# A change to a kernel

A Trainium2 kernel in raw Bass. Each change is traced through the code before it is run; then its result is given, and at the end why.

## The inputs

From the reference program:

~~~python
kernel_name = 'mk_adaln_ffn_d2_seqx_r4_058f0b'
~~~

The reference program's inputs, by name, type and shape:

~~~text
x: float32 [32, 64, 1024]
itok_B_0_7: int32 [32]
itok_B_78_3631: int32 [32]
L0_cond_W: float32 [1024, 1024]
L0_cond_Wr: float32 [8, 1024]
L0_cond_A: float32 [8, 16, 1024]
L0_cond_B: float32 [8, 1024, 16]
L0_ffn_Wq: float32 [64, 1024]
L0_ffn_Wr: float32 [48, 64]
L0_ffn_aux_keys: float32 [256, 64]
L0_ffn_aux_values: float32 [256, 1024]
L0_ffn_Wvd: float32 [64, 1024]
L0_ffn_Wvu: float32 [1024, 64]
L0_ffn_Wu1: float32 [256, 1024]
L0_ffn_bu1: float32 [256]
L0_ffn_Wu2: float32 [1, 256]
L0_ffn_bu2: float32 [1]
L0_ffn_gate_w1: float32 []
L0_ffn_gate_bias: float32 []
L0_ffn_log_rel: float32 [256]
L1_cond_log_dt: float32 [64]
L1_cond_C: float32 [64, 64, 2]
L1_cond_log_A_real: float32 [64, 64]
L1_cond_A_imag: float32 [64, 64]
L1_cond_D: float32 [64]
L1_ffn_c1_w: float32 [16, 1024]
L1_ffn_c2_w: float32 [3584, 16]
L1_ffn_w1: float32 [3584, 1024]
L1_ffn_w2t: float32 [3584, 1024]
~~~

## The kernel

This version passes the check below. Parts that the changes do not touch are left out, as marked.

~~~python
from contextlib import ExitStack
import numpy as np
import concourse.bass as bass
from concourse import mybir
F32 = mybir.dt.float32
F16 = mybir.dt.float16
I32 = mybir.dt.int32
ALU = mybir.AluOpType
ACT = mybir.ActivationFunctionType
AX_X = mybir.AxisListType.X
P = 128
B, H, L = 32, 64, 1024
TOK = B * H
KT = L // P
GT = 512
NG = TOK // GT
TPG = GT // P
BPT = P // H
HPG = H // NG
NE, RK = 8, 16
BOT, RD, NS = 64, 48, 256
UH = 256
SN = 64
TA, TB = 32, 32
# ... lines 25 to 30 left out
PAIR = 2 * P
STEP = 2
NT = TOK // P
SPC = NT // STEP
ST = STEP * P
# ... lines 36 to 39 left out
S_W = 64.0
S_R = 16.0
TWO_PI = 6.283185
LN2_HI, LN2_LO = 0.693359375, -2.12194440e-4
MAGIC = 12582912.0
# ... lines 45 to 50 stand in the diff
    c[:, C_TA:C_TA + TA] = TB * np.arange(TA)[::-1]
    c[:, C_POS:C_POS + KT] = np.arange(KT)[None] * P + np.arange(P)[::-1, None]
    c[:, C_EXP:C_EXP + NE] = np.arange(NE)
    c[:SN, C_PHA] = 0.25
    c[SN:, C_PHB] = 0.25
    c[:SN, C_SGN] = 1.0
    c[SN:, C_SGN] = -1.0
    c[:, C_ONE] = 1.0
    c[64, C_E64] = 1.0
    c[:, C_ID:] = np.eye(P)
    return c
class Arena:
    def __init__(self, region, words):
        self.region, self.words, self.at = region, words, 0
    def take(self, shape, dt=F32, parts=P):
        n = int(np.prod(shape))
        words = n if dt != F16 else (n + 1) // 2
        words = (words + 7) // 8 * 8
        ap = self.region[0:parts, self.at:self.at + words]
        if dt != F32:
            ap = ap.bitcast(dt)
        ap = ap[:, 0:n]
        self.at += words
        assert self.at <= self.words, (self.at, self.words)
        if len(shape) == 2:
            ap = ap.rearrange("p (a b) -> p a b", a=shape[0])
# ... lines 77 to 84 stand in the diff
        OUT = ctx.enter_context(nc.sbuf_tensor("OUT", [P, KT, TOK], F32))
        XF = ctx.enter_context(nc.sbuf_tensor("XF", [P, KT * TOK], F32))
        WORDS = 20440
        AR = ctx.enter_context(nc.sbuf_tensor("AR", [P, WORDS], F32))
        PS = ctx.enter_context(nc.psum_tensor("PS", [P, 8, 512], F32))
        PSH = PS[:, :, :].bitcast(F16)
        kp = [nc.dram_tensor(n, (H, KROWS), F16).ap() for n in ("taps_hi", "taps_lo")]
        xr = Arena(XF, KT * TOK)
        Wsp = [xr.take([KT, L], F16) for _ in range(2)]
        xsp = [xr.take([KT, GT], F16) for _ in range(2)]
        hsp = [xr.take([KT, GT], F16) for _ in range(2)]
        assert xr.at == KT * TOK
# ... lines 97 to 103 stand in the diff
        z_at = a.at - 2 * L
        z_all = AR[:, z_at:z_at + TOK]
# ... lines 106 to 115 left out
        ones = sq[:, 0:P]
# ... lines 117 to 123 left out
        MK = a.take([2 * NS])
        AV = a.take([2, 2 * BOT])
        SA = a.take([2 * NS])
# ... lines 127 to 134 stand in the diff
        seall = a.take([TOK // P])
        nm = a.take([2])
        v8 = a.take([8])
# ... lines 138 to 146 stand in the diff
        c = Arena(AR, WORDS)
        c.at = u1_at
        wvu32 = c.take([L])
# ... lines 150 to 159 stand in the diff
        w2r = [f.take([RING, L], F16) for _ in range(2)]
        m_at = f.at
# ... lines 162 to 173 left out
        f2.at = w2_at
        toep = [[f2.take([L], F16) for _ in range(2)] for _ in range(4)]
        c1s = [f2.take([KT, C1R], F16) for _ in range(2)]
        id32 = f2.take([P])
        len_i = f2.take([B], I32)
        len_f = f2.take([B])
        posF = f2.take([KT])
        nkf = f2.take([2, NT])
        f2.at = m_at
        y32 = f2.take([2, KT * 2 * B])
        f2.at = mk_at
        ymask = f2.take([KT, 2 * B])
        s_x = sem("x_loaded")
        s_xp = [sem(f"x_piece{i}_loaded") for i in range(KT // 2)]
        s_stage = [sem(f"stage{i}_loaded") for i in range(4)]
# ... lines 189 to 194 stand in the diff
        s_prev = sem("prep_evacuated")
        s_lg = sem("logits_ready")
# ... lines 197 to 206 left out
        s_hev = sem("h0_in_sbuf")
# ... lines 208 to 210 left out
        s_sq = sem("h0_squares_summed")
# ... lines 212 to 218 left out
        s_e = sem("attention_exp_done")
        s_st = sem("token_sums_ready")
        s_str = sem("token_sums_read")
# ... lines 222 to 228 left out
        s_kst = sem("taps_stored")
# ... lines 230 to 234 left out
        s_var = sem("variance_ready")
        s_lv = sem("log_variance_ready")
        s_lvs = sem("log_variance_sums_ready")
# ... lines 238 to 246 left out
        s_eT = sem("attention_turned")
# ... lines 248 to 258 left out
        s_x1 = sem("x1_ready")
        s_uh = sem("x1_hi_made")
        s_ul = sem("x1_lo_made")
        s_lenl = sem("lengths_loaded")
# ... lines 263 to 265 left out
        s_y = sem("y_masked")
# ... lines 267 to 272 left out
        s_a1h = sem("rank_hi_made")
        s_a1l = sem("rank_lo_made")
# ... lines 275 to 280 left out
        s_m = sem("hidden_masked")
        s_mh = sem("hidden_hi_made")
# ... lines 283 to 289 stand in the diff
            (Asp[0], Asp[1], AT.rearrange("(k p) e -> p k e", p=P), [KT, P], S_W),
        ]
        wt = WT.rearrange("(k p) o -> k p o", p=P)
# ... lines 293 to 297 left out
        u1v = Wu1T.rearrange("(k p) e -> p k e", p=P)
        pieces += [(U1[0][:, 4 * i:4 * i + 4, :], U1[1][:, 4 * i:4 * i + 4, :], u1v[:, 4 * i:4 * i + 4, :], [4, UH], 1.0)
                   for i in range(2)]
        NPC = len(pieces)
        N_A = 2
        XP = KT // 2
        BANK0 = [2, 3, 5, 6, 7, 2, 3, 5]
        WIDE = 5
        def h_bank(o, is_first):
            return BANK0[o] if is_first else 2 + o % 2
        def staged(n, shape):
            s = stage[n % 4][:, 0:int(np.prod(shape))]
            return s.rearrange("p (a b) -> p a b", a=shape[0]) if len(shape) == 2 else s
        def head_of(x, h, n):
            v = x.rearrange("p k (b h) -> p k h b", h=H)
# ... lines 313 to 339 stand in the diff
        def w2_source(it, half):
            return w2[bass.ds(it * P, P), half * 512:half * 512 + 512]
# ... lines 342 to 347 left out
        def chunk_pieces(s, phase, last=False):
# ... lines 349 to 374 left out
        KST_FIRST, KST_GROUP = 32, 32 * HPG
        def tap_rows(i, g, hh):
            src = kp[i][bass.ds(g * HPG + hh, 1), 0:L]
            return bass.AP(tensor=src.tensor, offset=src.offset, ap=[[TB, TA], [1, TB]])
        block = ctx.enter_context(nc.Block())
        @block.sync
        def _(sp):
# ... lines 382 to 390 stand in the diff
                sp.dma_start(staged(n, shape), src).then_inc(s_stage[n % 4], 16)
            sp.wait_ge(s_pz, 2)
            for i in range(2):
                sp.dma_start(kp[i][:, L:KROWS], zpad[0:H, :]).then_inc(s_kst, 16)
            sp.wait_ge(s_pre, 3)
            sp.wait_ge(s_prev, PREV)
            with sp.Fori(0, NG - 1) as g:
                sp.wait_ge(s_xh, XP + g)
                sp.dma_start(OUT[:, :, tok(g + 1)], xv[:, :, tok(g + 1)]).then_inc(s_x, 16)
                sp.wait_ge(s_kc, START + 2 * g + 2)
                for i in range(2):
                    for hh in range(HPG):
                        sp.dma_start(tap_rows(i, g, hh), ksp[i][:, hh, :]).then_inc(s_kst, 16)
            sp.wait_ge(s_kc, START + 2 * NG)
            for i in range(2):
                for hh in range(HPG):
                    sp.dma_start(tap_rows(i, NG - 1, hh), ksp[i][:, hh, :]).then_inc(s_kst, 16)
            sp.wait_ge(s_u, 2 * NG)
            for i in range(2):
# ... lines 410 to 417 stand in the diff
                    src = kp[j][bass.ds(h, 1), 0:L]
                    src = bass.AP(tensor=src.tensor, offset=src.offset, ap=[[1, P], [1, L]])
                    sp.dma_start(toep[i][j], src).then_inc(s_tp[i], 16)
            def piece(n, par, dst, src, first=False):
                if not first:
                    sp.wait_ge(s_fhi, n - 1)
                    sp.wait_ge(s_flo, n - 1)
                sp.dma_start(dst, src).then_inc(s_fst[par], 16)
# ... lines 426 to 436 left out
            def w1_piece(q, par):
                src = w1L[0:1, 0:P, 0:512]
                at = (q // 2) * (P * KT * PAIR) + (2 * (q % 2) + par) * 512
                src = bass.AP(tensor=src.tensor, offset=src.offset + at, ap=[[KT * PAIR, P], [1, 512]])
# ... lines 441 to 463 left out
            for j in range(SPC):
                w = 4 if j < SPC - 1 else 2
                for o in range(0, KT, w):
                    sp.wait_ge(s_oa, START + OP * (SPC * (NC - 1) + j) + (o + w) // 2)
                    sp.dma_start(ov[:, o:o + w, j * ST:j * ST + ST], OUT[:, o:o + w, j * ST:j * ST + ST]).then_inc(s_out, 16)
                    stores += 1
            sp.wait_ge(s_out, 16 * stores)
        @block.tensor
        def _(pe):
            def mm3(dst, lhs, rhs, k, n, more=False):
                (lh, ll), (rh, rl) = lhs, rhs
                pe.matmul(dst, lh, rh, start=(k == 0), stop=False)
# ... lines 476 to 501 stand in the diff
                mm.then_inc(s_z, 1)
            def group(g, is_first=False):
                def x_split(k):
                    if is_first and k % 2 == 0:
                        pe.wait_ge(s_xh, k // 2 + 1)
                        pe.wait_ge(s_xl, k // 2 + 1)
# ... lines 508 to 511 left out
                def lora(o):
                    dst = PS[:, h_bank(o, is_first), :]
# ... lines 514 to 517 left out
                def logits():
                    for t in range(TPG):
                        for k in range(KT):
                            mm = mm3(PS[:, 0, NE * t:NE * t + NE], [x[:, k, t * P:t * P + P] for x in xsp],
                                     [w[:, k, :] for w in Rsp], k, KT)
                    mm.then_inc(s_lg, 1)
                def down(ks=range(KT)):
                    for k in ks:
                        mm = mm3(PS[:, 1, :], [w[:, k, :] for w in Asp], [x[:, k, :] for x in xsp], k, KT)
                    if k == KT - 1:
                        mm.then_inc(s_ha, 1)
                def turn_gates():
                    pe.wait_ge(s_gx, g + 1)
                    for t in range(TPG):
                        mm = pe.transpose(PS[:, 4, t * P:t * P + P], Gx[:, t * P:t * P + P], ident)
                    mm.then_inc(s_gT, 1)
                if is_first:
                    pe.wait_ge(s_shi, N_A)
                    pe.wait_ge(s_slo, N_A)
# ... lines 537 to 548 stand in the diff
                    pe.wait_ge(s_hgh, g + 1)
                    pe.wait_ge(s_hgl, g + 1)
                    for o in range(WIDE):
                        lora(o)
                    for o in range(WIDE, KT):
# ... lines 554 to 560 stand in the diff
                    logits()
                    pe.wait_ge(s_scr, START + TPG * g)
                    down()
                    for o in range(KT):
                        pe.wait_ge(s_hev, START + KT * g + o - 1)
# ... lines 566 to 572 left out
                            lora(0)
                        lora(o)
# ... lines 575 to 581 stand in the diff
                    pe.wait_ge(s_hh, KT * g + k + 1)
                    pe.wait_ge(s_hl, KT * g + k + 1)
                    mm = mm3(PS[0:BOT + 1, 5, :], [w[:, k, :] for w in Qsp], [x[:, k, :] for x in hsp], k, KT)
                mm.then_inc(s_q, 1)
                for n in range(2):
                    for k in range(KT):
                        mm = mm3(PS[:, 6 + n, :], [w[:, k, n * P:n * P + P] for w in U1], [x[:, k, :] for x in hsp], k, KT)
                    mm.then_inc(s_u, 1)
                pe.wait_ge(s_qT, g + 1)
                def scores(t):
                    pe.wait_ge(s_scr, START + TPG * g + t - 1)
# ... lines 593 to 597 left out
                for h in range(HPG):
                    mm = pe.matmul(PS[0:TA, 5, h * TB:h * TB + TB], ph[1][:, h, :], ph[0][:, h, :], start=True, stop=True)
# ... lines 600 to 602 left out
                for t in range(TPG):
# ... lines 604 to 607 left out
                    mm = pe.matmul(PS[:, 6, 8 + t:9 + t], gl[:, 1, c], wu2s[:, 1:2], start=False, stop=True)
                mm.then_inc(s_st, 1)
                scores(2)
                scores(3)
            group(0, is_first=True)
            with pe.Fori(1, NG - 1) as g:
                group(g)
# ... lines 615 to 621 stand in the diff
                pe.wait_ge(s_dg, g + 1)
                pe.matmul(PS[:, g, :], ones, diag[g].rearrange("p t c -> p (t c)"), start=True, stop=True).then_inc(s_gb, 1)
            pe.wait_ge(s_wh, 1)
            pe.wait_ge(s_wl, 1)
            with pe.Fori(0, NG) as g:
# ... lines 627 to 636 stand in the diff
            pe.wait_ge(s_ulp, 3 * KT * NG // 4)
            with pe.Fori(0, H // 8) as q:
# ... lines 639 to 645 stand in the diff
                        dst = bank[:, d:KT, i % 2, :]
                        th, tl = [t[:, (KT - 1 - d) * P:(KT - d) * P] for t in toep[i % 4]]
# ... lines 648 to 650 left out
                        mm = pe.matmul(dst, tl, uh, start=False, stop=(d == KT - 1))
                    mm.then_inc(s_cv, 1)
            pe.wait_ge(s_fhi, N_C1)
            pe.wait_ge(s_flo, N_C1)
            pe.wait_ge(s_yh, START + H // 2)
            pe.wait_ge(s_yl, START + H // 2)
            with pe.Fori(0, NG // 2) as g2:
                for j in range(2):
                    pe.wait_ge(s_a1l, START + 2 * g2)
                    for k in range(KT):
                        mm = mm3(PS[0:C1R, 4 + j, :], [w[:, k, :] for w in c1s],
# ... lines 662 to 665 left out
            def inter(n, s, j, t):
                if not first(n):
                    pe.wait_ge(s_mk, STEP * n + t - 1)
                T = STEP * j + t
                pe.matmul(PS[:, t, :], a1s[:, T * P:T * P + P], c2s[:, bass.ds(s * CI * P, CI * P)],
                          start=True, stop=True).then_inc(s_in, 1)
            def hidden(n, phase, j, t):
                if not first(n):
                    pe.wait_ge(s_m, STEP * n + t - 1)
                T, (a_, b_) = STEP * j + t, W1_SLOTS[phase]
                dst = PS[:, 2 + t, :]
                def operands(k):
                    if isinstance(k, int):
                        y = [x[:, k, T * P:T * P + P] for x in fsp]
                        return y, [w[:, a_:b_ + 1:b_ - a_, k, :] for w in w1r]
                    y = [x[:, bass.ds(k, 1), T * P:T * P + P].rearrange("p a b -> p (a b)") for x in fsp]
                    return y, [w[:, a_:b_ + 1:b_ - a_, bass.ds(k, 1), :].rearrange("p s a b -> p s (a b)") for w in w1r]
                (yh, yl), (wh, wl) = operands(0)
                pe.matmul(dst, yh, wh, start=True, stop=False)
                pe.matmul(dst, yh, wl, start=False, stop=False)
                with pe.Fori(1, tiles[T]) as k:
                    (kh, kl), (vh, vl) = operands(k)
                    pe.matmul(dst, kh, vh, start=False, stop=False)
                    pe.matmul(dst, kh, vl, start=False, stop=False)
                    pe.matmul(dst, kl, vh, start=False, stop=False)
                pe.matmul(dst, yl, wh, start=False, stop=True).then_inc(s_g1, 1)
            def turn(n, t):
                pe.wait_ge(s_mh, STEP * n + t + 1)
                pe.wait_ge(s_ml, STEP * n + t + 1)
                if not first(n):
                    pe.wait_ge(s_mTs, STEP * n + t - 1)
                for part in range(2):
                    for i in range(CI):
# ... lines 699 to 712 stand in the diff
                for j in range(SPC):
                    n = SPC * s + j
# ... lines 715 to 720 left out
                    pe.wait_ge(s_mTs, STEP * n + STEP)
                    for o in range(KT):
# ... lines 723 to 727 left out
                        dst = PS[:, 6 + o // 2 % 2, (o % 2) * ST:(o % 2) * ST + ST]
                        for k in range(CI):
                            r = (CI * phase + k) % RING
                            mm = mm3(dst, [w[:, r, o * P:o * P + P] for w in w2r], [msp[j % 2][:, part, k, :] for part in range(2)],
# ... lines 732 to 743 left out
                    chunk(s + j, j)
            chunk(NC - 1, (NC - 1) % BODY, last=True)
# ... lines 746 to 778 stand in the diff
                               PS[:, 6, :].rearrange("p (t n c) -> p n t c", t=2, n=2), ACT.Copy).then_inc(s_eTs, 1)
            def reading(g):
                act.wait_ge(s_z, g + 1)
                act.activation(z_all[:, bass.ds(g * GT, GT)], PS[:, 5, :], ACT.Copy).then_inc(s_zc, 1)
            def group(g, is_first=False, last=False):
# ... lines 784 to 786 left out
                act.activation(gTs, PS[:, 4, :], ACT.Copy).then_inc(s_gTs, 1)
                act.wait_ge(s_hg, g + 1)
                act.activation(hgsp[0], hg32, ACT.Copy).then_inc(s_hgh, 1)
                for o in range(KT):
                    act.wait_ge(s_base, KT * g + o + 1)
                    act.wait_ge(s_oadd, START + KT * g + o - 1)
                    act.wait_ge(s_sq, START + 2 * (KT * g + o - 1))
# ... lines 794 to 812 stand in the diff
                act.wait_ge(s_q, g + 1)
                act.activation(qT[0:BOT + 1, :], PS[0:BOT + 1, 5, :], ACT.Copy).then_inc(s_qT, 1)
                for n in range(2):
                    act.wait_ge(s_u, 2 * g + n + 1)
                    act.activation(gl[:, n, :], PS[:, 6 + n, :], ACT.Gelu_apprx_tanh, bias=bu1s[:, n:n + 1]).then_inc(s_gl, 1)
                for t in range(TPG):
                    act.wait_ge(s_t, TPG * g + t + 1)
# ... lines 820 to 825 stand in the diff
            group(NG - 1, last=True)
            for half in range(2):
                turned_memory(NG - 1, half)
# ... lines 829 to 837 stand in the diff
                act.wait_ge(s_zg, g + 1)
                act.activation(zsp[:, bass.ds(g, 1), :].rearrange("p a t -> p (a t)"), z_all[:, bass.ds(g * GT, GT)],
                               ACT.Copy).then_inc(s_zh, 1)
            for g in range(NG):
                high_memory(g)
            with act.Fori(0, NG) as g:
                for o in range(KT):
                    act.wait_ge(s_x1, START + KT * g + o + 1)
                    act.activation(fsp[0][:, o, tok(g)], OUT[:, o, tok(g)], ACT.Copy).then_inc(s_uh, 1)
            act.wait_ge(s_lenl, 48)
# ... lines 848 to 870 left out
            def first_w2(j):
                tile, half = w2_first[j]
# ... lines 873 to 897 left out
            def chunk(s, phase, last=False):
                what = chunk_pieces(s, phase, last)
                def pieces_of(js):
                    for j in js:
# ... lines 902 to 911 left out
                        ring, _, at = what[j]
# ... lines 913 to 931 left out
        def _(dve):
            done = [0]
            def step(ins):
                ins.then_inc(s_dve, 1)
                done[0] += 1
                dve.wait_ge(s_dve, done[0])
            dve.memset(zpad, 0.0).then_inc(s_pz, 1)
            dve.memset(Dall, 0.0).then_inc(s_pz, 1)
            def lo_piece(n):
                hi, lo, _, shape, scale = pieces[n]
                dve.wait_ge(s_shi, n + 1)
# ... lines 943 to 953 stand in the diff
            done[0] = 1
            dve.wait_ge(s_small, 16 * NSM)
# ... lines 956 to 960 left out
            dve.reciprocal(t_[0], t_[0]).then_inc(s_dsm, 1)
# ... lines 962 to 965 left out
            def wide(ap, n):
                return ap.unsqueeze(2).broadcast_to([P, TPG, n])
# ... lines 968 to 973 stand in the diff
                step(dve.scalar_tensor_tensor(out=Lg, in0=PS[:, 0, 0:TPG * NE].rearrange("p (t e) -> p t e", t=TPG),
                                              scalar=1.0 / S_R, in1=b5[:, TPG * g:TPG * g + TPG, :], op0=ALU.mult, op1=ALU.add))
# ... lines 976 to 1007 left out
                if not last:
                    dve.wait_ge(s_xh, XP + g + 1)
                    dve.tensor_tensor(xsp[1], OUT[:, :, tok(g + 1)], xsp[0], ALU.subtract).then_inc(s_xl, 1)
                for t in range(TPG):
                    dve.wait_ge(s_sc, TPG * g + t + 1)
                    dve.tensor_tensor(SA.rearrange("p (a n) -> p a n", a=2), PS[:, 1 + 3 * (t % 2), :].rearrange("p (a n) -> p a n", a=2),
                                      lrel.unsqueeze(1).broadcast_to([P, 2, NS]), ALU.add).then_inc(s_scr, 1)
                    dve.wait_ge(s_scr, START + TPG * g + t + 1)
                    step(dve.max(v8, SA[:, 0:NS]))
                    dve.wait_ge(s_e, START + TPG * g + t)
                    step(dve.match_replace(tm, v8, SA[:, 0:NS], -3.0e38))
# ... lines 1019 to 1027 stand in the diff
                step(dve.scalar_tensor_tensor(out=kf[:, :, TB - 1], in0=Dall[:, bass.ds(g * HPG, HPG)], scalar=S_W,
                                              in1=kf[:, :, TB - 1], op0=ALU.mult, op1=ALU.add))
                dve.tensor_copy(ksp[0], kf).then_inc(s_kc, 1)
                dve.wait_ge(s_kc, START + 2 * g + 1)
# ... lines 1032 to 1046 stand in the diff
            step(dve.tensor_scalar(gate[:, 5, :], gate[:, 2, :], gate[:, 3, 2:3], 0.5, ALU.mult, ALU.mult))
            step(dve.scalar_tensor_tensor(out=gate[:, 5, :], in0=gate[:, 4, :], scalar=2.5, in1=gate[:, 5, :], op0=ALU.mult, op1=ALU.add))
            step(dve.tensor_scalar(gate[:, 5, :], gate[:, 5, :], 0.0, 5.0, ALU.max, ALU.min))
            step(dve.tensor_scalar(gate[:, 6, :], gate[:, 5, :], -0.5, 1.0 / 1.5, ALU.add, ALU.mult))
            dve.tensor_scalar(gate[:, 6, :], gate[:, 6, :], 0.0, 1.0, ALU.max, ALU.min).then_inc(s_un, 1)
# ... lines 1052 to 1054 left out
            dve.wait_ge(s_e, START + NG * TPG)
# ... lines 1056 to 1062 left out
            dve.scalar_tensor_tensor(out=wvu[1][0:BOT, :], in0=wvu32[0:BOT, :], scalar=S_W, in1=wvu[0][0:BOT, :], op0=ALU.mult,
                                     op1=ALU.subtract).then_inc(s_wl, 1)
            for g in range(NG):
# ... lines 1066 to 1070 left out
                dve.wait_ge(s_zg, g + 1)
                dve.tensor_tensor(zsp[BOT:2 * BOT, g, :], z[BOT:2 * BOT, :], zsp[BOT:2 * BOT, g, :], ALU.subtract).then_inc(s_zl, 1)
# ... lines 1073 to 1083 stand in the diff
            for k in range(KT):
                for c in range(2):
# ... lines 1086 to 1131 left out
            def first_w2(j):
                tile, half = w2_first[j]
# ... lines 1134 to 1173 left out
            def chunk(s, phase, last=False):
                what = chunk_pieces(s, phase, last)
                def pieces_of(js):
                    for j in js:
                        if j < len(what):
                            ring, _, at = what[j]
# ... lines 1180 to 1212 left out
        def _(pool):
            done = [0]
            def step(ins):
                ins.then_inc(s_pool, 1)
                done[0] += 1
                pool.wait_ge(s_pool, done[0])
# ... lines 1219 to 1222 left out
            def fraction(out_, a_, tmp):
                ts(tmp, a_, MAGIC, -MAGIC, ALU.add, ALU.add)
                tt(out_, a_, tmp, ALU.subtract)
# ... lines 1226 to 1232 stand in the diff
            ts(r2, k2, -LN2_HI, 0.0, ALU.mult, ALU.add)
            tt(r2, logs, r2, ALU.add)
# ... lines 1235 to 1326 left out
def kernel(**inputs):
# ... lines 1328 to 1333 left out
    bands2 = np.zeros((C1R, INTER), np.float32)
    for i in range(3):
# ... lines 1336 to 1341 stand in the diff
        "WrT": v["L0_cond_Wr"].T,
        "AT": v["L0_cond_A"].reshape(NE * RK, L).T,
# ... lines 1344 to 1347 left out
        "keysT": v["L0_ffn_aux_keys"].T,
        "valuesT": v["L0_ffn_aux_values"].T,
# ... lines 1350 to 1365 stand in the diff
        "w1L": turned(v["L1_ffn_w1"]).reshape(IT // 2, PAIR, KT, P).transpose(0, 3, 2, 1).reshape(IT // 2, P, KT * PAIR),
# ... lines 1367 to 1373 stand in the diff
    for name, a in arrays.items():
        a = np.ascontiguousarray(a)
# ... lines 1376 to 1381 left out
~~~

## The check

Each version is built for the chip and then run in the instruction-level simulator with its race detector on. The run must end, and the outputs must be finite and agree with the reference within bounds. A version can fail by a data race, a semaphore race, a deadlock, NaN or inf, wrong values, a read of memory that it has not written, or a refusal by the build. The simulator fills memory that was never written with NaN and refuses most reads of bytes that still belong to an earlier tile. The race detector takes semaphore waits and drains, with what follows from them, as order. Queue order serves between TensorE's matmuls and transposes, except in the row-tile case below; on another engine it does not order a compute instruction's write after an earlier compute instruction's read, whatever the distance. It also counts as data races, when nothing orders them, two engines on one PSUM bank and 32-partition quadrant, reads included; two matmuls from different row tiles of one tiling mode into one bank and quadrant; and two Pool instructions in which different Q7 cores both read or both write the same 16 partitions, the cores being counted from each operand's start partition. A wait on an engine's compute instruction covers its earlier compute instructions. Most reads of SBUF or PSUM bytes last written under another tensor's name are refused, padding included.

## Change 1, to the kernel above

~~~diff
--- before.py
+++ after.py
@@ -45,6 +45,11 @@
 BIG = 1.0e30
 C_TB, C_TA, C_POS, C_EXP, C_PHA, C_PHB, C_SGN, C_ONE, C_E64, C_ID = 0, 32, 64, 72, 80, 81, 82, 83, 84, 85
 C_N = C_ID + P
+K_REL = C_N
+K_SCAL = K_REL + NS
+K_BU1, K_WU2 = K_SCAL + 3, K_SCAL + 5
+K_MODE = K_WU2 + 2
+K_N = K_MODE + 5 * H
 def shape_constants():
     c = np.zeros((P, C_N), np.float32)
     c[:, C_TB:C_TB + TB] = np.arange(TB)[::-1]
@@ -77,8 +82,8 @@
         elif len(shape) == 3:
             ap = ap.rearrange("p (a b c) -> p a b c", a=shape[0], b=shape[1])
         return ap
-def build(nc, xT, WT, WrT, AT, BT, WqT, Wr, Wr2T, keysT, valuesT, WvdT, WvuT, Wu1T, bu1, Wu2, bu2, gate_w1,
-          gate_bias, log_rel, log_dt, Cri, lar, aim, Dh, c1P, c2T, w1L, w2, ids, lens, consts, out):
+def build(nc, xT, WT, WrT, AT, BT, WqT, Wr, Wr2T, keysT, valuesT, WvdT, WvuT, Wu1T, packed, Dh, c1P, c2T, w1L, w2, ids,
+          lens, out):
     with ExitStack() as ctx:
         def sem(name):
             return ctx.enter_context(nc.semaphore(name))
@@ -97,7 +102,9 @@
         xr = Arena(XF, KT * TOK)
         fsp = [xr.take([KT, TOK], F16) for _ in range(2)]
         a = Arena(AR, WORDS)
-        cst = a.take([C_N])
+        cst = a.take([K_N])
+        lrel = cst[:, K_REL:K_REL + NS]
+        scal, bu1s, wu2s = cst[:, K_SCAL:K_SCAL + 3], cst[:, K_BU1:K_BU1 + 2], cst[:, K_WU2:K_WU2 + 2]
         stage = [a.take([L]) for _ in range(4)]
         e_g = stage[0].rearrange("p (t n) -> p t n", t=TPG)
         eT = stage[1].rearrange("p (n t) -> p n t", n=2)
@@ -127,8 +134,7 @@
         tm = a.take([NS])
         ph = [a.take([HPG, TB]) for _ in range(3)]
         mg = [a.take([HPG, TB]) for _ in range(2)]
-        lrel = a.take([NS])
-        small = a.take([20, SN])
+        small = a.take([15, H])
         gts = a.take([7, TPG * NE])
         gs = a.take([6, TPG])
         st = a.take([3, TOK // P])
@@ -138,9 +144,6 @@
         gate = a.take([12, NT])
         b5 = gate[:, 0:NE, :].rearrange("p a b -> p (a b)").rearrange("p (t e) -> p t e", t=NT)
         zpad = gate[:, NE:12, :].rearrange("p a b -> p (a b)").bitcast(F16)
-        scal = a.take([8])
-        bu1s = a.take([2])
-        wu2s = a.take([2])
         ids_i = tm[:, 0:TOK // P].bitcast(I32)
         ids_f = tm[:, TOK // P:2 * TOK // P]
         Dall = a.take([H], F32, TA)
@@ -150,10 +153,12 @@
         wvu = [c.take([L], F16) for _ in range(2)]
         ident = cst[:, C_ID:C_ID + P]
         diag = [x.rearrange("p (t c) -> p t c", t=TPG) for x in (gl[:, 0, :], gl[:, 1, :], MK, SA)]
-        logs, exps = small[:, 0:2, :], small[:, 2:4, :]
+        modes = cst[:, K_MODE:K_N].rearrange("p (a h) -> p a h", a=5)
+        logs, exps = modes[:, 0:2, :], small[:, 0:2, :]
         dt_s, are_s = exps[:, 0, :], exps[:, 1, :]
-        aim_s, cr_s, ci_s, R_s, th_s, s1_s, s2_s = (small[:, i, :] for i in range(4, 11))
-        t_ = [small[:, 11 + i, :] for i in range(9)]
+        aim_s, cr_s, ci_s = (modes[:, i, :] for i in range(2, 5))
+        R_s, th_s, s1_s, s2_s = (small[:, i, :] for i in range(2, 6))
+        t_ = [small[:, 6 + i, :] for i in range(9)]
         f = Arena(AR, WORDS)
         w1r = [f.take([RING // 2, KT, PAIR], F16) for _ in range(2)]
         w2_at = f.at
@@ -189,6 +194,7 @@
         s_shi = sem("stage_hi_made")
         s_slo = sem("stage_lo_made")
         s_small = sem("small_loaded")
+        s_fold = sem("folded_operands_loaded")
         s_xh = sem("x_hi_made")
         s_xl = sem("x_lo_made")
         s_pre = sem("prep_product")
@@ -283,7 +289,7 @@
         s_ml = sem("hidden_lo_made")
         s_o = sem("ffn_out_ready")
         s_oa = sem("ffn_out_added")
-        START = 2
+        START = 4
         from_start = [s_str, s_scr, s_hev, s_kc, s_gl, s_oadd, s_sq, s_x1, s_y, s_yh, s_yl, s_a1l, s_oa, s_o, s_e]
         pieces = [
             (Rsp[0], Rsp[1], WrT.rearrange("(k p) e -> p k e", p=P), [KT, NE], S_R),
@@ -313,27 +319,19 @@
             return v[:, :, bass.ds(h, n), :] if n > 1 else v[:, :, bass.ds(h, 1), :].rearrange("p k c b -> p k (c b)")
         def tok(g):
             return bass.ds(g * GT, GT)
-        small_loads = [
-            (cst, consts), (bu1s, bu1), (wu2s, Wu2),
-            (scal[:, 0:1], bu2.partition_broadcast(P)), (scal[:, 1:2], gate_w1.partition_broadcast(P)),
-            (scal[:, 2:3], gate_bias.partition_broadcast(P)),
-            (lrel, log_rel.partition_broadcast(P)),
-        ]
         idv = ids.rearrange("(t c) -> c t", c=BPT)
+        small_loads = [(cst, packed), (Dall[TA - 1:TA, :], Dh)]
         small_loads += [(ids_i[H * i:H * i + H, :], idv[i].partition_broadcast(H)) for i in range(BPT)]
-        for half in range(2):
-            r = slice(SN * half, SN * half + SN)
-            small_loads += [(logs[r, 1, :], lar), (aim_s[r, :], aim), (cr_s[r, :], Cri[0]), (ci_s[r, :], Cri[1])]
-        small_loads += [(logs[:, 0, :], log_dt.partition_broadcast(P)), (Dall[TA - 1:TA, :], Dh)]
         vT = OUT[:, :, (NG - 1) * GT:(NG - 1) * GT + NS]
         spare = OUT[:, :, NG * GT - NS:NG * GT]
         fold_keys, fold_rk = spare[0:BOT, 0, :], spare[0:RD, 1, :]
         fold_wr, fold_wr2 = spare[0:RD, 2, 0:BOT], spare[0:BOT, 3, 0:RD]
         vdT = [spare[:, 4 + k // 4, BOT * (k % 4):BOT * (k % 4) + BOT] for k in range(KT)]
+        NSM = len(small_loads)
         small_loads += [(fold_wr, Wr), (fold_wr2, Wr2T), (fold_keys, keysT), (vT, valuesT.rearrange("(k p) n -> p k n", p=P))]
         small_loads += [(spare[:, 4 + i, :].rearrange("p (k e) -> p k e", k=4),
                          WvdT.rearrange("(k p) e -> p k e", p=P)[:, 4 * i:4 * i + 4, :]) for i in range(2)]
-        NSM = len(small_loads)
+        NSF = len(small_loads)
         w1v = w1L.rearrange("t p c -> (t p) c")
         def w1_source(pair, q):
             return w1v[bass.ds(pair * P, P), q * 512:q * 512 + 512]
@@ -382,9 +380,9 @@
             xv = xT.rearrange("(k p) t -> p k t", p=P)
             ov = out.rearrange("(k p) t -> p k t", p=P)
             for n, (hi, lo, src, shape, _) in enumerate(pieces):
-                if N_A <= n < N_A + KT and n % 2 == 0:
-                    k = n - N_A
-                    sp.dma_start(OUT[:, k:k + 2, 0:GT], xv[:, k:k + 2, 0:GT]).then_inc(s_xp[k // 2], 16)
+                if n == N_A:
+                    for k in range(0, KT, 2):
+                        sp.dma_start(OUT[:, k:k + 2, 0:GT], xv[:, k:k + 2, 0:GT]).then_inc(s_xp[k // 2], 16)
                 if n >= 4:
                     sp.wait_ge(s_shi, n - 3)
                     sp.wait_ge(s_slo, n - 3)
@@ -410,8 +408,8 @@
                 sp.dma_start(wvu32[BOT * i:BOT * i + BOT, :], WvuT).then_inc(s_wvu, 16)
             sp.wait_ge(s_aux, KT * NG)
             sp.dma_start(len_i, lens.partition_broadcast(P)).then_inc(s_lenl, 16)
-            sp.dma_start(posF, consts[:, C_POS:C_POS + KT], allow_slow_non_contiguous=True).then_inc(s_lenl, 16)
-            sp.dma_start(id32, consts[:, C_ID:C_ID + P]).then_inc(s_lenl, 16)
+            sp.dma_start(posF, packed[:, C_POS:C_POS + KT], allow_slow_non_contiguous=True).then_inc(s_lenl, 16)
+            sp.dma_start(id32, packed[:, C_ID:C_ID + P], allow_slow_non_contiguous=True).then_inc(s_lenl, 16)
             sp.wait_ge(s_kst, 32 + 32 * HPG * NG)
             def toeplitz(h, i):
                 for j in range(2):
@@ -476,26 +474,28 @@
                 pe.matmul(dst, lh, rl, start=False, stop=False)
                 return pe.matmul(dst, ll, rh, start=False, stop=(k == n - 1 and not more))
             def fold():
-                pe.wait_ge(s_small, 16 * NSM)
+                pe.wait_ge(s_fold, 16 * (NSF - NSM))
                 pe.matmul(PS[0:RD, 4, 0:NS], fold_wr2, fold_keys, start=True, stop=True).then_inc(s_pre, 1)
                 for n in range(2):
                     for k in range(KT):
-                        mm = pe.matmul(PS[:, 1, BOT * n:BOT * n + BOT], vT[:, k, n * P:n * P + P], vdT[k],
+                        mm = pe.matmul(PS[:, 4, NS + BOT * n:NS + BOT * n + BOT], vT[:, k, n * P:n * P + P], vdT[k],
                                        start=(k == 0), stop=(k == KT - 1))
                 mm.then_inc(s_pre, 1)
-                pe.wait_ge(s_prev, 1)
+            def fold_router():
+                pe.wait_ge(s_prev, 4)
                 pe.matmul(PS[0:BOT, 4, 0:NS], fold_wr, fold_rk, start=True, stop=True).then_inc(s_pre, 1)
                 pe.wait_ge(s_prev, PREV)
-            def read_memory(g):
-                for t in range(TPG):
-                    pe.wait_ge(s_e, START + TPG * g + t + 1)
-                    if t == 2:
+            def read_memory(g, part):
+                if part < 2:
+                    pe.wait_ge(s_e, START + TPG * g + 2 * part + 2)
+                    if part:
                         pe.wait_ge(s_eTs, 2 * g + 1)
-                    for n in range(2):
-                        at = ((t % 2) * 2 + n) * P
-                        mm = pe.transpose(PS[:, 6, at:at + P], e_g[:, t, n * P:n * P + P], ident)
-                    if t % 2:
-                        mm.then_inc(s_eT, 1)
+                    for t in range(2 * part, 2 * part + 2):
+                        for n in range(2):
+                            at = ((t % 2) * 2 + n) * P
+                            mm = pe.transpose(PS[:, 6, at:at + P], e_g[:, t, n * P:n * P + P], ident)
+                    mm.then_inc(s_eT, 1)
+                    return
                 pe.wait_ge(s_eTs, 2 * g + 2)
                 for n in range(2):
                     mm = pe.matmul(PS[:, 5, :], AV[:, n, :], eT[:, n, :], start=(n == 0), stop=(n == 1))
@@ -537,12 +537,15 @@
                     for k in range(KT):
                         x_split(k)
                         down([k])
-                        if k == KT - 1:
-                            logits()
+                    logits()
+                    for k in range(KT):
                         pe.wait_ge(s_shi, N_A + k + 1)
                         pe.wait_ge(s_slo, N_A + k + 1)
                         for o in range(WIDE):
                             base(o, [k])
+                        if k == 2:
+                            fold()
+                    fold_router()
                     pe.wait_ge(s_shi, NPC)
                     pe.wait_ge(s_slo, NPC)
                     turn_gates()
@@ -554,7 +557,6 @@
                         pe.wait_ge(s_hev, START + o - WIDE + 1)
                         base(o)
                         lora(o)
-                    fold()
                 else:
                     pe.wait_ge(s_xh, XP + g)
                     pe.wait_ge(s_xl, XP + g)
@@ -575,7 +577,8 @@
                         if o == 2:
                             pe.wait_ge(s_str, START + g)
                             pe.wait_ge(s_kc, START + 2 * g)
-                            read_memory(g - 1)
+                        if 2 <= o < 5:
+                            read_memory(g - 1, o - 2)
                 pe.wait_ge(s_one, 1)
                 pe.wait_ge(s_zc, g)
                 for k in range(KT):
@@ -615,7 +618,8 @@
             group(NG - 1)
             pe.wait_ge(s_str, START + NG)
             pe.wait_ge(s_kc, START + 2 * NG)
-            read_memory(NG - 1)
+            for part in range(3):
+                read_memory(NG - 1, part)
             pe.wait_ge(s_lvs, 1)
             pe.matmul(PS[:, 7, 0:1], ones, gate[:, 3, 0:1], start=True, stop=True).then_inc(s_gsum, 1)
             for g in range(NG):
@@ -627,10 +631,10 @@
                 pe.wait_ge(s_zh, g + 1)
                 pe.wait_ge(s_zl, g + 1)
                 for o in range(KT):
-                    pe.wait_ge(s_x1, START + KT * g + o - 1)
+                    pe.wait_ge(s_x1, START + KT * g + o - 3)
                     z = zsp[:, bass.ds(g, 1), :].rearrange("p a t -> p (a t)")
-                    pe.matmul(PS[:, 6 + o % 2, :], wvu[0][:, o * P:o * P + P], z, start=True, stop=False)
-                    pe.matmul(PS[:, 6 + o % 2, :], wvu[1][0:BOT, o * P:o * P + P], z[0:BOT, :], start=False, stop=True)\
+                    pe.matmul(PS[:, 4 + o % 4, :], wvu[0][:, o * P:o * P + P], z, start=True, stop=False)
+                    pe.matmul(PS[:, 4 + o % 4, :], wvu[1][0:BOT, o * P:o * P + P], z[0:BOT, :], start=False, stop=True)\
                       .then_inc(s_aux, 1)
             pe.wait_ge(s_uh, KT * NG)
             pe.wait_ge(s_ul, KT * NG // 4)
@@ -639,7 +643,7 @@
                 for i in range(8):
                     pair = i // 2
                     if i % 2 == 0:
-                        pe.wait_ge(s_y, START + 4 * q)
+                        pe.wait_ge(s_y, START + 4 * q + pair - 3)
                     pe.wait_ge(s_tp[i % 4], 32 * (2 * q + i // 4 + 1))
                     bank = PS[:, pair, :].rearrange("p (i c b) -> p i c b", i=KT, c=2)
                     for d in range(KT):
@@ -699,14 +703,14 @@
                         at = (part * CI + i) * P
                         mm = pe.transpose(PSH[:, 4 + t, at:at + P], mtok[t][:, part, i * P:i * P + P], idF)
                 mm.then_inc(s_mT, 1)
-            pe.wait_ge(s_a1h, NG)
-            pe.wait_ge(s_a1l, START + NG)
             pe.wait_ge(s_fhi, N_C2)
             pe.wait_ge(s_flo, N_C2)
             for t in range(STEP):
+                hidden(0, 0, 0, t)
+            pe.wait_ge(s_a1h, NG)
+            pe.wait_ge(s_a1l, START + NG)
+            for t in range(STEP):
                 inter(0, 0, 0, t)
-            for t in range(STEP):
-                hidden(0, 0, 0, t)
             for t in range(STEP):
                 turn(0, t)
             def chunk(s, phase, last=False):
@@ -746,33 +750,36 @@
         @block.scalar
         def _(act):
             act.wait_ge(s_pz, 2)
-            for dst, src in small_loads:
+            for dst, src in small_loads[:NSM]:
                 act.dma_start(dst, src, allow_slow_non_contiguous=True).then_inc(s_small, 16)
+            for dst, src in small_loads[NSM:]:
+                act.dma_start(dst, src, allow_slow_non_contiguous=True).then_inc(s_fold, 16)
             def hi_piece(n):
                 hi, _, _, shape, scale = pieces[n]
                 act.wait_ge(s_stage[n % 4], 16 * (n // 4 + 1))
                 act.activation(hi, staged(n, shape), ACT.Copy, scale=scale).then_inc(s_shi, 1)
+            def folded():
+                act.wait_ge(s_pre, 2)
+                act.activation(fold_rk, PS[0:RD, 4, 0:NS], ACT.Copy).then_inc(s_prev, 1)
+                act.activation(MK[0:BOT, NS:2 * NS], fold_keys, ACT.Copy, scale=BOT ** -0.5).then_inc(s_prev, 1)
+                for i in range(2):
+                    act.activation(AV[:, :, BOT * i:BOT * i + BOT], PS[:, 4, NS:NS + 2 * BOT].rearrange("p (n c) -> p n c", n=2),
+                                   ACT.Copy).then_inc(s_prev, 1)
             hi_piece(0)
             hi_piece(1)
             for n in range(N_A, NPC):
-                if n < N_A + KT and n % 2 == 0:
-                    k = n - N_A
-                    act.wait_ge(s_xp[k // 2], 16)
-                    act.activation(xsp[0][:, k:k + 2, :], OUT[:, k:k + 2, 0:GT], ACT.Copy).then_inc(s_xh, 1)
+                if n == N_A:
+                    for k in range(0, KT, 2):
+                        act.wait_ge(s_xp[k // 2], 16)
+                        act.activation(xsp[0][:, k:k + 2, :], OUT[:, k:k + 2, 0:GT], ACT.Copy).then_inc(s_xh, 1)
                 hi_piece(n)
+                if n == N_A + KT - 2:
+                    folded()
             act.wait_ge(s_pool, POOL_HALF)
             act.activation(t_[1], t_[1], ACT.Sin, scale=TWO_PI).then_inc(s_rexp, 1)
             act.activation(t_[2], t_[2], ACT.Sin, scale=TWO_PI / 2).then_inc(s_rexp, 1)
-            def folded():
-                act.wait_ge(s_pre, 1)
-                act.activation(fold_rk, PS[0:RD, 4, 0:NS], ACT.Copy).then_inc(s_prev, 1)
-                act.activation(MK[0:BOT, NS:2 * NS], fold_keys, ACT.Copy, scale=BOT ** -0.5).then_inc(s_prev, 1)
-                act.wait_ge(s_pre, 2)
-                for i in range(2):
-                    act.activation(AV[:, :, BOT * i:BOT * i + BOT], PS[:, 1, 0:2 * BOT].rearrange("p (n c) -> p n c", n=2),
-                                   ACT.Copy).then_inc(s_prev, 1)
-                act.wait_ge(s_pre, 3)
-                act.activation(MK[0:BOT, 0:NS], PS[0:BOT, 4, 0:NS], ACT.Copy, scale=RD ** -0.5).then_inc(s_prev, 1)
+            act.wait_ge(s_pre, 3)
+            act.activation(MK[0:BOT, 0:NS], PS[0:BOT, 4, 0:NS], ACT.Copy, scale=RD ** -0.5).then_inc(s_prev, 1)
             def turned_memory(g, half):
                 act.wait_ge(s_eT, 2 * g + half + 1)
                 act.activation(eT[:, :, half * 2 * P:half * 2 * P + 2 * P].rearrange("p n (t c) -> p n t c", t=2),
@@ -794,19 +801,16 @@
                     act.activation(h32[:, o % 2, :], PS[:, h_bank(o, is_first), :], ACT.Copy, scale=1.0 / S_W).then_inc(s_hev, 1)
                     act.wait_ge(s_hev, START + KT * g + o + 1)
                     act.activation(hsp[0][:, o, :], h32[:, o % 2, :], ACT.Copy).then_inc(s_hh, 1)
-                    if not is_first and o in (1, 2, 3):
-                        if o < 3:
-                            turned_memory(g - 1, o - 1)
-                        else:
-                            reading(g - 1)
+                    if not is_first and o in (2, 3):
+                        turned_memory(g - 1, o - 2)
+                    if not is_first and o == 5:
+                        reading(g - 1)
                     if o == 4:
                         act.wait_ge(s_ph, g + 1)
                         for i in range(3):
                             act.activation(ph[i], ph[i], ACT.Sin, scale=TWO_PI).then_inc(s_phd, 1)
                         for i in range(2):
                             act.activation(mg[i], mg[i], ACT.Exp).then_inc(s_phd, 1)
-                if is_first:
-                    folded()
                 if not last:
                     act.wait_ge(s_x, 16 * g + 16)
                     act.activation(xsp[0], OUT[:, :, tok(g + 1)], ACT.Copy).then_inc(s_xh, 1)
@@ -820,6 +824,10 @@
                     at = bass.ds(TPG * g + t, 1)
                     act.activation(e_g[:, t, :], tm, ACT.Exp, bias=nm[:, t % 2:t % 2 + 1],
                                    accum_out=seall[:, at]).then_inc(s_e, 1)
+                    if t == 1 and last:
+                        act.wait_ge(s_var, 1)
+                        act.activation(gate[:, 2, :], gate[:, 1, :], ACT.Ln, bias=1.0).then_inc(s_lv, 1)
+                        act.activation(gate[:, 4, :], st[:, 2, :], ACT.Sigmoid, bias=scal[:, 0:1]).then_inc(s_lv, 1)
             group(0, is_first=True)
             with act.Fori(1, NG - 1) as g:
                 group(g)
@@ -829,9 +837,6 @@
             reading(NG - 1)
             act.wait_ge(s_wvu, 32)
             act.activation(wvu[0], wvu32, ACT.Copy, scale=S_W).then_inc(s_wh, 1)
-            act.wait_ge(s_var, 1)
-            act.activation(gate[:, 2, :], gate[:, 1, :], ACT.Ln, bias=1.0).then_inc(s_lv, 1)
-            act.activation(gate[:, 4, :], st[:, 2, :], ACT.Sigmoid, bias=scal[:, 0:1]).then_inc(s_lv, 1)
             act.wait_ge(s_un, 1)
             act.activation(gate[:, 7, :], gate[:, 6, :], ACT.Sigmoid, bias=scal[:, 2:3], scale=scal[:, 1:2]).then_inc(s_sg, 1)
             def high_memory(g):
@@ -943,11 +948,11 @@
                 dve.scalar_tensor_tensor(out=lo, in0=staged(n, shape), scalar=scale, in1=hi, op0=ALU.mult,
                                          op1=ALU.subtract).then_inc(s_slo, 1)
             for n in range(N_A + KT):
-                if n >= N_A and n % 2 == 0:
-                    k = n - N_A
-                    dve.wait_ge(s_xh, k // 2 + 1)
-                    dve.tensor_tensor(xsp[1][:, k:k + 2, :], OUT[:, k:k + 2, 0:GT], xsp[0][:, k:k + 2, :], ALU.subtract)\
-                       .then_inc(s_xl, 1)
+                if n == N_A:
+                    for k in range(0, KT, 2):
+                        dve.wait_ge(s_xh, k // 2 + 1)
+                        dve.tensor_tensor(xsp[1][:, k:k + 2, :], OUT[:, k:k + 2, 0:GT], xsp[0][:, k:k + 2, :], ALU.subtract)\
+                           .then_inc(s_xl, 1)
                 lo_piece(n)
             dve.memset(Qsp[0][:, :, BOT:BOT + 1], 1.0).then_inc(s_dve, 1)
             dve.memset(Qsp[1][:, :, BOT:BOT + 1], 0.0).then_inc(s_one, 1)
@@ -968,6 +973,19 @@
             def row(ap):
                 return ap.unsqueeze(1).broadcast_to([P, TPG, NE])
             iota = cst[:, C_EXP:C_EXP + NE]
+            def token_sums(g):
+                dve.wait_ge(s_st, g + 1)
+                dve.tensor_copy(st[:, :, bass.ds(TPG * g, TPG)], PS[:, 6, 0:3 * TPG].rearrange("p (a t) -> p a t", a=3))\
+                   .then_inc(s_str, 1)
+            def variances():
+                dve.wait_ge(s_str, START + NG)
+                dve.wait_ge(s_sq, START + 2 * KT * NG)
+                dve.wait_ge(s_kst, KST_FIRST)
+                step(dve.memset(ones, 1.0))
+                step(dve.tensor_scalar(gate[:, 0, :], st[:, 0, :], 1.0 / L, None, ALU.mult))
+                step(dve.tensor_tensor(gate[:, 1, :], gate[:, 0, :], gate[:, 0, :], ALU.mult))
+                dve.scalar_tensor_tensor(out=gate[:, 1, :], in0=st[:, 1, :], scalar=1.0 / L, in1=gate[:, 1, :], op0=ALU.mult,
+                                         op1=ALU.subtract).then_inc(s_var, 1)
             def group(g, last=False):
                 dve.wait_ge(s_lg, g + 1)
                 Lg = t8(0)
@@ -1019,9 +1037,13 @@
                     step(dve.tensor_tensor(tm, tm, SA[:, 0:NS], ALU.is_equal))
                     step(dve.scalar_tensor_tensor(out=tm, in0=tm, scalar=-BIG, in1=SA[:, NS:2 * NS], op0=ALU.mult, op1=ALU.add))
                     dve.tensor_reduce(nm[:, t % 2:t % 2 + 1], tm, AX_X, ALU.max, negate=True).then_inc(s_t, 1)
-                dve.wait_ge(s_st, g + 1)
-                dve.tensor_copy(st[:, :, bass.ds(TPG * g, TPG)], PS[:, 6, 0:3 * TPG].rearrange("p (a t) -> p a t", a=3))\
-                   .then_inc(s_str, 1)
+                    if t == 1:
+                        token_sums(g)
+                        if last:
+                            variances()
+                    if t == 2 and last:
+                        dve.wait_ge(s_lv, 2)
+                        dve.tensor_reduce(gate[:, 3, 0:1], gate[:, 2, :], AX_X, ALU.add).then_inc(s_lvs, 1)
                 dve.wait_ge(s_k, g + 1)
                 dve.wait_ge(s_kst, KST_FIRST + g * KST_GROUP)
                 step(dve.tensor_scalar(kf, PS[0:TA, 5, :].rearrange("p (h b) -> p h b", h=HPG), 2.0 * S_W, None, ALU.mult))
@@ -1032,15 +1054,6 @@
                 dve.tensor_tensor(ksp[1], kf, ksp[0], ALU.subtract).then_inc(s_kc, 1)
             for g in range(NG):
                 group(g, last=(g == NG - 1))
-            dve.wait_ge(s_str, START + NG)
-            dve.wait_ge(s_sq, START + 2 * KT * NG)
-            step(dve.memset(ones, 1.0))
-            step(dve.tensor_scalar(gate[:, 0, :], st[:, 0, :], 1.0 / L, None, ALU.mult))
-            step(dve.tensor_tensor(gate[:, 1, :], gate[:, 0, :], gate[:, 0, :], ALU.mult))
-            dve.scalar_tensor_tensor(out=gate[:, 1, :], in0=st[:, 1, :], scalar=1.0 / L, in1=gate[:, 1, :], op0=ALU.mult,
-                                     op1=ALU.subtract).then_inc(s_var, 1)
-            dve.wait_ge(s_lv, 2)
-            dve.tensor_reduce(gate[:, 3, 0:1], gate[:, 2, :], AX_X, ALU.add).then_inc(s_lvs, 1)
             dve.wait_ge(s_gsum, 1)
             step(dve.tensor_scalar(gate[:, 3, 1:2], PS[:, 7, 0:1], 1.0 / TOK, 1e-6, ALU.mult, ALU.add))
             step(dve.reciprocal(gate[:, 3, 2:3], gate[:, 3, 1:2]))
@@ -1073,11 +1086,12 @@
             with dve.Fori(0, NG) as g:
                 for o in range(KT):
                     dve.wait_ge(s_aux, KT * g + o + 1)
-                    dve.scalar_tensor_tensor(out=OUT[:, o, tok(g)], in0=PS[:, 6 + o % 2, :], scalar=1.0 / S_W, in1=OUT[:, o, tok(g)],
+                    dve.scalar_tensor_tensor(out=OUT[:, o, tok(g)], in0=PS[:, 4 + o % 4, :], scalar=1.0 / S_W, in1=OUT[:, o, tok(g)],
                                              op0=ALU.mult, op1=ALU.add).then_inc(s_x1, 1)
-                    if o % 4 == 0:
-                        dve.wait_ge(s_uh, KT * g + o + 1)
-                        dve.tensor_tensor(fsp[1][:, o, tok(g)], OUT[:, o, tok(g)], fsp[0][:, o, tok(g)], ALU.subtract)\
+                    if o % 4 == 2:
+                        k = o - 2
+                        dve.wait_ge(s_uh, KT * g + k + 1)
+                        dve.tensor_tensor(fsp[1][:, k, tok(g)], OUT[:, k, tok(g)], fsp[0][:, k, tok(g)], ALU.subtract)\
                            .then_inc(s_ul, 1)
             dve.wait_ge(s_lenf, 1)
             dve.wait_ge(s_aux, KT * NG)
@@ -1226,7 +1240,7 @@
             for one in from_start:
                 pool.sem_inc(one, START)
             pool.wait_ge(s_small, 16 * NSM)
-            k2, r2, p2, e2 = (small[:, 11 + 2 * i:13 + 2 * i, :] for i in range(4))
+            k2, r2, p2, e2 = (small[:, 6 + 2 * i:8 + 2 * i, :] for i in range(4))
             ts(logs, logs, -87.0, 88.0, ALU.max, ALU.min)
             ts(k2, logs, float(np.log2(np.e)), MAGIC, ALU.mult, ALU.add)
             ts(k2, k2, -MAGIC, 0.0, ALU.add, ALU.add)
@@ -1336,6 +1350,14 @@
         bands[:, RB * i:RB * i + RANK] = turned(v["L1_ffn_c1_w"]).T
         bands2[RB * i:RB * i + RANK] = v["L1_ffn_c2_w"].T
     Cm = v["L1_cond_C"]
+    def rows(x):
+        return np.broadcast_to(np.asarray(x).reshape(1, -1), (P, np.asarray(x).size))
+    modes = [v["L1_cond_log_A_real"].T, v["L1_cond_A_imag"].T, Cm[:, :, 0].T, Cm[:, :, 1].T]
+    packed = np.concatenate(
+        [shape_constants(), rows(v["L0_ffn_log_rel"]), rows(v["L0_ffn_bu2"]), rows(v["L0_ffn_gate_w1"]),
+         rows(v["L0_ffn_gate_bias"]), v["L0_ffn_bu1"].reshape(2, P).T, v["L0_ffn_Wu2"].reshape(2, P).T,
+         rows(v["L1_cond_log_dt"])] + [np.concatenate([m, m], axis=0) for m in modes], axis=1)
+    assert packed.shape == (P, K_N)
     arrays = {
         "xT": v["x"].transpose(2, 0, 1).reshape(L, TOK),
         "WT": v["L0_cond_W"].T,
@@ -1350,16 +1372,7 @@
         "WvdT": v["L0_ffn_Wvd"].T,
         "WvuT": v["L0_ffn_Wvu"].T,
         "Wu1T": v["L0_ffn_Wu1"].T,
-        "bu1": v["L0_ffn_bu1"].reshape(2, P).T,
-        "Wu2": v["L0_ffn_Wu2"].reshape(2, P).T,
-        "bu2": v["L0_ffn_bu2"].reshape(1),
-        "gate_w1": v["L0_ffn_gate_w1"].reshape(1),
-        "gate_bias": v["L0_ffn_gate_bias"].reshape(1),
-        "log_rel": v["L0_ffn_log_rel"],
-        "log_dt": v["L1_cond_log_dt"],
-        "Cri": Cm.transpose(2, 1, 0),
-        "lar": v["L1_cond_log_A_real"].T,
-        "aim": v["L1_cond_A_imag"].T,
+        "packed": packed,
         "Dh": v["L1_cond_D"].reshape(1, H),
         "c1P": bands,
         "c2T": bands2,
@@ -1367,7 +1380,6 @@
         "w2": v["L1_ffn_w2t"],
         "ids": v["itok_B_0_7"],
         "lens": v["itok_B_78_3631"],
-        "consts": shape_constants(),
     }
     nc = _bacc.Bacc("TRN2", target_bir_lowering=False, num_devices=1)
     given, args = {}, []
~~~

### Trace

1. The diff, hunk by hunk.
 - K_* columns are added, and `cst` grows to K_N. `lrel`, `scal`, `bu1s`, `wu2s` and `modes` become slices of it, and `small` shrinks to 15 rows.
 - `build` takes `packed`. `s_fold` is new, and START goes from 2 to 4.
 - `small_loads` is split at NSM/NSF. The first x pieces are issued together.
 - `fold` moves to k==2 with AV products in bank 4; `fold_router` is split off; `read_memory` has three parts.
 - The x1 loop uses banks 4..7. The convolution wait is per pair. `hidden` moves before the a1 waits.
 - ACT: `folded`, `turned_memory`, `reading`, Ln and Sigmoid move.
 - DVE: `token_sums`, `variances` and the `s_lvs` reduction move into the t loop, and the `s_ul` split shifts to o%4==2.
 - Host: `packed` is built.

2. Layout of `packed`. C_N = 85+128 = 213; K_REL 213, K_SCAL 469, K_BU1 472, K_WU2 474, K_MODE 476, K_N 796. The host widths are 213+256+1+1+1+2+2+64+4*64 = 796. The scalar order bu2, gate_w1, gate_bias matches `scal` 0, 1, 2. Mode rows are log_dt, log_A_real, A_imag, C0, C1, which match `logs` = 0:2 and `aim_s, cr_s, ci_s` = 2..4. `Cm[:, :, 0].T` equals the old Cri[0]. Each 64-row matrix is doubled to 128, as the two old half loads did. The values agree.

3. Space. `cst` goes from 216 to 800 words (+584). Removed are `lrel` 256, `small` 1280-960 = 320, and 24 for the three small takes. The net is -16 words, so the passing total still fits. `small` rows: exps 0,1; R..s2 2..5; `t_` 6..14. Pool's k2..e2 take 6..13, the same `t_[0..7]` as before.

4. Is every `cst` reader ordered after its DMA? DVE and Pool wait `s_small` at 16*NSM, with NSM = 4. PE first reads `ident` after `s_gx`, which descends from DVE's wait. ACT reads `bu1s` after `s_gT`. PE's former `s_small` wait is not needed for these. The fold operands have `s_fold`, 6 loads, waited at 96 by PE. ACT reads `fold_keys` only after `s_pre` 2, so that wait carries over.

5. Fold in bank 4. Open base groups at k==2 sit in banks 2,3,5,6,7, and logits and down in 0 and 1. Bank 4 is untouched, so no `first_mm` there clears an open sum. The Trainium skill's PSUM page says such a clear affects bits only, so the finished [0:48, 0:256] data survives the AV groups. ACT starts reading at `s_pre` 2, after the last fold matmul. `fold_router` waits `s_prev` 4 (fold_rk, MK, two AV), writes bank 4, then waits PREV before `turn_gates`. No collision occurs.

6. Can the fold waits make a cycle? PE's fold needs `s_shi`/`s_slo` 5. ACT enters `folded` after hi_piece(8), so `s_shi` is 9, and DVE makes pieces 0..8 without PE. After `folded`, ACT makes piece 9, which PE needs for k=7 (10). The router needs that and `s_prev` 4. ACT's final MK copy waits `s_pre` 3 after the Sins, whose POOL_HALF wait also preceded the gate copies before. Some of DVE's later lo pieces are in omitted lines, but PE has already issued `s_lg` and `s_ha`. No loop is visible. SP issues all x pieces at n==2 before any wait, so ACT's four x waits end.

7. `read_memory` parts, group g≥1. At o=2 PE issues part 0. ACT at o=2 copies half 0, giving `s_eTs` 2(g-1)+1. PE at o=3 finishes its base and lora first, then part 1; ACT's o=3 copy then has `s_eT`. Part 2 at o=4 needs `s_eTs` 2g; `reading` at ACT o=5 needs `s_z`. PE's o=5 needs only `s_hev` for earlier outputs. Bank 6 is protected by `s_str` before part 0, bank 5 by `s_kc` before and `s_zc` g afterwards. `eT` is rewritten only after `reading` waited `s_z`; `e_g` only after both `s_eT` values. The tail calls the three parts in order and ACT answers likewise.

8. Earlier `token_sums`. PE increments `s_st` before scores(2), and scores(0), (1) need only earlier `s_scr`, so DVE's wait after t=1 is met. Bank 6 is not rewritten until `s_str` is seen. In the last group `variances` writes gate rows 0,1, which overlay `b5`; its last read was the `step` on Lg earlier in that group. `s_kst` ≥ 32 was already met in group 0. ACT has issued exp t=1 before waiting `s_var`; DVE's t=2 wait on START+4g+2 is therefore met, and `s_lv` 2 follows. PE needs nothing from these in between. Does `ones`, over `sq`, lose its contents? Its `sq` users end by `s_sq` START+2*KT*NG and `s_st`. Whether `kf` or `ksp` shares those words lies in omitted lines and stays open.

9. START = 4. The smallest waits are START-3 = 1 for `s_x1` and `s_y`, START-2 for `s_sq`; the Pool increment uses START. For x1, o=4, g=0 waits START+1: output 0 has been added, the previous holder of bank 4. At g=3, o=7 it waits START+28, which is output g=3, o=3, bank 7. At entry, `s_zh` covers ACT's reads of 5 and 6, and `s_zl` covers DVE's reads of 4 and 7. Matching indices `4 + o % 4` stand on both sides.

10. `s_ul` split. At o=2 DVE waits `s_uh` for k=0, and at o=6 for k=4. ACT's `s_uh` follows `s_x1` for that k, which orders DVE's own write before its read. Two increments per g give 8 = KT*NG//4.

11. Convolution. q=0 waits 1..4 for pairs 0..3. q=1, pair 0 waits START+1, the first masked pair; q=7, pair 3 waits START+28, pair 3 of q=6. The total of 32 agrees with H//2 used for `s_yh`. The `s_y` increment line is omitted; the old START+4*q wait fits one per pair.

12. `hidden` first. Banks 2,3 were last read for y; `s_yh` and `s_yl` at START+32 are already waited. The weights keep their `s_fhi`/`s_flo` N_C2 waits. `inter` in banks 0,1 still has both a1 waits before it. Whether the a1 waits also covered a weight piece cannot be seen in printed lines.

13. Arguments. `posF` and `id32` read `packed` at the old columns. Dict order (Wu1T, packed, Dh, c1P ...) follows the signature.

14. Weighing. No printed line shows a missing order or a cycle. The riskiest new access is the reuse of bank 4 by the early fold; `pe.wait_ge(s_prev, 4)` and `pe.wait_ge(s_prev, PREV)` close it. What remains is unseen aliasing of `sq` and the weight counts. The forecast is a pass.

Verdict before the run: it passes the check (chance of passing: 83 in 100).

### Result

The version failed with a data race.

~~~text
PsumBankConflict: PSUM bank conflict (core 0): Activation READ(PS) and the earlier PE WRITE(PS) both use PSUM bank 5, partitions 0-31, and nothing orders them: the earlier instruction is PE instruction #378 and engine Activation is only synchronized with PE instructions through #358.
Prior Instruction I-1578 :  PE Matmult out=[dt.float32@PS_set+2560:[[4096, 65], [1, 512]]] in=[dt.float16@XF_set+31744:[[32768, 128], [1, 512]], dt.float16@AR_set+18374:[[40880, 128], [1, 65]]] start_tensor_calc=False stop_tensor_calc=False tile_size=(128, 128) tile_position=(0, 0) 
Current Instruction I-10932 : ACT Activation wait:S[h0_squares_summed]>=16 out=[dt.float32@AR_set+10096:[[20440, 128], [1, 512]]] in=[dt.float32@PS_set+2560:[[4096, 128], [1, 512]], 0, 0.015625, 0] func=ActivationFunctionType.Copy  update:S[h0_in_sbuf]++1
~~~

## Trying a fix

ACT's wait `s_sq` >= 16 = START + 2 * (o - 1) gives o = 7, group 0: its `s_hev` copy reads bank 5 (`BANK0[7]`; offset 2560 = 5 * 512). PE's 65-row write is the `Qsp` product into `PS[0:BOT + 1, 5, :]`. Its k = 0 needs only the first `s_hh` and `s_hl`; the last output's `s_hev` wait, START + 3, covers outputs 0 to 2. Formerly `fold()` ended PE's first-group branch, waiting `s_prev` PREV, and ACT reached `folded()` only after copying all eight outputs. Moving both removed that order. PE must see all eight copies before the product: a wait at the old `fold()` place suffices, since later groups keep outputs in banks 2 and 3. Banks 6 and 7 are safe: their products follow k = 7's `s_hh`.

~~~diff
--- before.py
+++ after.py
@@ -558,4 +558,5 @@
                         base(o)
                         lora(o)
+                    pe.wait_ge(s_hev, START + KT)
                 else:
                     pe.wait_ge(s_xh, XP + g)
~~~

START + KT counts Pool's START and group 0's eight copies, so the bank 5 read precedes the product. ACT's later `s_hev` increments follow group 1's PE work, hence the wait. No new cycle is expected: the same loop already needs `s_hh` 8, which follows the eighth copy, before any PE increment. No space changes. The remaining risk is a later fault that this stop hid, such as `ones` over `sq` or the weight waits before `hidden`. Chance of passing: 83 in 100.

The patched version passed the check.

The run bears out the missing order on bank 5; it is a simulator result, as the patched version was not run on a chip. The patch cures the fault and keeps the change. "needs only the first `s_hh` and `s_hl`" omits `s_one`, which orders no copy.

## Why change 1 failed

The rule, in both the message and the Trainium skill's PSUM page, is that two engines must not be unordered on one bank and quadrant. The wait for `s_prev` at PREV protected the copy while it stood after PE's o loop and ACT's `folded()` stood after the eight copies, and nothing replaced it there. A chip can be harmed: a collision, or output 7 overwritten by the k=0 matmul with `start`.

The trace in hindsight. Step 5 went wrong by omission. It followed bank 4 only and ended "No collision occurs". Step 6 tested the moved fold for cycles, but no step listed what `pe.wait_ge(s_prev, PREV)` had ordered at its old place. Step 14 named that wait as closing the riskiest access, bank 4, and did not ask what its departure left open.

Step 14's "No printed line shows a missing order or a cycle" is false: `BANK0`, the `s_hh` wait of the product and the removed `fold()` and `if is_first: folded()` are all printed, and together they show the gap.

Step 5's list of banks is right; logits and down, in banks 0 and 1, are complete before the base loop. The counts in steps 2, 3, 9, 10 and 11 hold on a recount.

To carry over. When a cross-engine wait, or an increment that it counts, moves earlier, list every access on the other engine that the wait covered at its old place, and check that each later access that conflicts with one of them, in PSUM by bank and quadrant, is still ordered after it by this wait or by another.
